# A change to a kernel

A Trainium2 kernel in raw Bass. Each change is traced through the code before it is run; then its result is given, and at the end why.

## The inputs

From the reference program:

~~~python
kernel_name = 'mk_adj_ffn_d1_adj_r2_e8e964'
~~~

The reference program's inputs, by name, type and shape:

~~~text
x: float32 [32, 256, 128]
adj: float32 [32, 256, 256]
nodemask: float32 [32, 256]
L0_gnn_W: float32 [128, 128]
L0_gnn_b: float32 [128]
L0_gnn_a1: float32 [128]
L0_gnn_a2: float32 [128]
L0_gnn_att_b: float32 []
L0_ffn_gate_w: float32 [128, 16]
L0_ffn_gate_b: float32 [16]
L0_ffn_w1: float32 [16, 128, 256]
L0_ffn_b1: float32 [16, 256]
L0_ffn_w2: float32 [16, 256, 128]
L0_ffn_b2: float32 [16, 128]
L0_ffn_gamma: float32 [128]
L0_ffn_beta: float32 [128]
~~~

## The kernel

This version passes the check below. Parts that the changes do not touch are left out, as marked.

~~~python
from contextlib import ExitStack
import concourse.bass as bass
from concourse import mybir
F32 = mybir.dt.float32
BF16 = mybir.dt.bfloat16
I32 = mybir.dt.int32
U32 = mybir.dt.uint32
ALU = mybir.AluOpType
ACT = mybir.ActivationFunctionType
AX = mybir.AxisListType.X
P = 128
D = 128
GRAPHS, NODES = 32, 256
TPG = NODES // P
PAIRS = GRAPHS // 2
RSQRT_BITS = 0x5F3759DF
GUESS_BITS = RSQRT_BITS - (1 << 30) - (1 << 22)
TPP = 2 * TPG
TILES = GRAPHS * TPG
TOKENS = GRAPHS * NODES
XCHUNKS = ((0, 4), (4, 8)) + tuple((lo, lo + 8) for lo in range(8, TILES, 8))
EARLY_X = 3
TPX = max(hi - lo for lo, hi in XCHUNKS)
EXPERTS, HID, TOPK = 16, 256, 2
assert EXPERTS == PAIRS
FC = HID // P
BT = 256
TPB = BT // P
ITEMS = TOKENS * TOPK
FULL = (ITEMS - EXPERTS * (BT - 1)) // BT + 1
TAILS = (ITEMS - FULL * BT) // P + EXPERTS - 1
UNITS = FULL + TAILS
AHEAD = FULL - TAILS
ORDER = tuple(range(AHEAD)) + tuple(b for i in range(TAILS) for b in (AHEAD + i, FULL + i))
IN_RING = 11
RING = 4
OUT_RING = 8
CAP = TOKENS + P
PAD_ROW = EXPERTS * CAP
RES, TO, WEIGHT = D, 2 * D, 2 * D + 1
RW = 2 * D + 2
HA = D + 2
W2_AT = TPG * HA
GT = 4
GROUPS = TILES // GT
CRING = 4
GOT_RING = 6
STORE_LAG = 3
CBANKS = 4
LOOP_FROM, LOOP_TO = 4, PAIRS - 2
SCATTERS = TPP * TOPK
EPS = 1e-5
def begun(turn, ago=1):
    return not isinstance(turn, int) or turn >= ago
def tiles_of(u):
    return TPB if ORDER[u] < FULL else 1
def sent(u, ring):
    return sum(tiles_of(v) for v in range(u % ring, u + 1, ring))
def valid(pair):
    return not isinstance(pair, int) or 0 <= pair < PAIRS
def build(nc, x, adj, nodemask, gnn_w, gnn_b, gnn_a1, gnn_a2, att_b, gate_w, gate_b, w1, w2, b1, b2, gamma, beta, out):
    ctx = ExitStack()
    with ctx:
        def sb(name, shape, dt=F32):
            return ctx.enter_context(nc.sbuf_tensor(name, shape, dt))
        def sem(name):
            return ctx.enter_context(nc.semaphore(name))
        sorted_x = nc.dram_tensor("sorted_x", (PAD_ROW + P, RW), F32, kind="Internal").ap()
        b2_even = nc.dram_tensor("b2_even", (EXPERTS, D), F32, kind="Internal").ap()
        token_y = nc.dram_tensor("token_y", (TOKENS * TOPK, D), F32, kind="Internal").ap()
        ident_aug = sb("ident_aug", [P, HA])
        ident = ident_aug[:, 0:P]
        before = sb("before", [P, P], BF16)
# ... lines 74 to 81 left out
        neg_half = sb("neg_half", [P, TPX])
        eps_t = sb("eps_t", [P, 1])
        w_raw = sb("w_raw", [D, D])
        w_less = sb("w_less", [D, D])
# ... lines 86 to 97 left out
        gate_aug = sb("gate_aug", [P, 2, EXPERTS])
        gamma_bc = sb("gamma_bc", [P, D])
        beta_bc = sb("beta_bc", [P, D])
        mask_t = sb("mask_t", [P, TILES])
# ... lines 102 to 128 left out
        chosen = sb("chosen", [P, TPP, EXPERTS], BF16)
        count = sb("count", [P, EXPERTS])
        row_of = sb("row_of", [P, TPP, EXPERTS])
        picked = sb("picked", [P, TPP, TOPK, EXPERTS])
        rows = sb("rows", [P, 2, TPP, TOPK], I32)
        cnt_i = sb("cnt_i", [P, 2, EXPERTS], I32)
        held = sb("held", [P, EXPERTS])
        nblk = sb("nblk", [P, 2, EXPERTS])
        last_blk = sb("last_blk", [P, 2, EXPERTS])
        taken = sb("taken", [P, EXPERTS])
        start_row = sb("start_row", [P, 2, EXPERTS])
        past = sb("past", [P, 2, EXPERTS])
        picks = sb("picks", [P, 2, 2, EXPERTS])
        blk = sb("blk", [P, 2, 6])
        entry = sb("entry", [P, 2, 2])
        tab = sb("tab", [1, 2 * P], I32)
        fill_row = sb("fill_row", [P, EXPERTS], I32)
        xb = sb("xb", [P, IN_RING, TPB, RW])
        w2_sb = sb("w2_sb", [P, EXPERTS, FC * D])
        w1_sb = sb("w1_sb", [P, IN_RING, HID])
        b1_sb = sb("b1_sb", [P, FC, EXPERTS])
        b2_bc = sb("b2_bc", [P, EXPERTS, D])
        xbT = sb("xbT", [P, RING, BT])
        hid = sb("hid", [P, RING, FC, BT])
        yb = sb("yb", [P, OUT_RING, TPB, D])
        w2_raw = w1_sb[:, 0:2, :]
        centre = hid[:, 0, 0, 0:P]
        b2_raw = hid[:, 1, 0, 0:EXPERTS]
        b2_less = hid[0:EXPERTS, 2, 0, 0:D]
        got = sb("got", [P, GOT_RING, GT, TOPK, D])
        squares = sb("squares", [P, 2, GT, D])
        rs3 = sb("rs3", [P, CRING, 3, GT])
        z = sb("z", [P, CRING, GT, D])
        psum = ctx.enter_context(nc.psum_tensor("psum", [P, 8, 512], F32))
        xT_ps, adjT_ps, h_ps, s1_ps, agg_ps, route_ps = (
            psum[:, 0, :], psum[:, 1:3, :], psum[:, 3, :], psum[:, 4, :], psum[:, 5:7, :], psum[:, 7, :])
        agg_v = agg_ps[:, :, 0:TPG * (D + 1)].rearrange("p g (t c) -> p g t c", c=D + 1)
        h_v = h_ps[:, 0:TPG * HA].rearrange("p (t c) -> p t c", c=HA)
        gate_v = route_ps[:, 0:TPP * EXPERTS].rearrange("p (t e) -> p t e", e=EXPERTS)
        rank_v = route_ps[:, TPP * EXPERTS:2 * TPP * EXPERTS].rearrange("p (t e) -> p t e", e=EXPERTS)
        total_v = route_ps[:, 2 * TPP * EXPERTS:(2 * TPP + 1) * EXPERTS]
        weights_in, consts_in, late_in = sem("weights_in"), sem("consts_in"), sem("late_in")
        w2_in = [sem(f"w2_in{p}") for p in range(2)]
        b2_ready, b2_kept = sem("b2_ready"), sem("b2_kept")
        const_done, gate_ready = sem("const_done"), sem("gate_ready")
        pool_step, dve_step = sem("pool_step"), sem("dve_step")
        setup_pe, setup_dve = sem("setup_pe"), sem("setup_dve")
        x_in = [sem(f"x_in{c}") for c in range(len(XCHUNKS))]
        adj_in_s = [sem(f"adj_in{p}") for p in range(2)]
        stats1, rstd1_done, xn_done = sem("stats1"), sem("rstd1_done"), sem("xn_done")
        xT_done, xT_copied = sem("xT_done"), sem("xT_copied")
        adjT_g, h_g, s1_done, h_sb_g, sig_g, att_g = (
            sem("adjT_g"), sem("h_g"), sem("s1_done"), sem("h_sb_g"), sem("sig_g"), sem("att_g"))
        agg_g, xmid_done = sem("agg_g"), sem("xmid_done")
        rstd2_done, xn2_done, xrow_done = sem("rstd2_done"), sem("xn2_done"), sem("xrow_done")
        x_kept = sem("x_kept")
        x2T_done, x2T_copied, gate_done = sem("x2T_done"), sem("x2T_copied"), sem("gate_done")
        chosen_done, rank_done, ranks_used, rows_done = (
            sem("chosen_done"), sem("rank_done"), sem("ranks_used"), sem("rows_done"))
        scattered = [sem(f"scattered{p}") for p in range(2)]
        fill_done, table_cols, table_ps, table_done, filled = (
            sem("fill_done"), sem("table_cols"), sem("table_ps"), sem("table_done"), sem("filled"))
        unit_in = [sem(f"unit_in{q}") for q in range(IN_RING)]
        w1_in = [sem(f"w1_in{q}") for q in range(IN_RING)]
        xbT_ps_done, xbT_done, l1_done, hid_done, l2_done, yb_done = (
            sem("xbT_ps_done"), sem("xbT_done"), sem("l1_done"), sem("hid_done"), sem("l2_done"), sem("yb_done"))
        yb_out = [sem(f"yb_out{q}") for q in range(OUT_RING)]
        b1_in, b2_in = sem("b1_in"), sem("b2_in")
        got_in = [sem(f"got_in{q}") for q in range(GOT_RING)]
        summed, squared, square_sums, std_done, z_done, res_done = (
            sem("summed"), sem("squared"), sem("square_sums"), sem("std_done"), sem("z_done"), sem("res_done"))
        res_out = [sem(f"res_out{q}") for q in range(CRING)]
        pool_passed, dve_passed, sp_passed = sem("pool_passed"), sem("dve_passed"), sem("sp_passed")
        def free_after(i, slot):
            return 16 * SCATTERS * ((i - slot) // 2)
        x_v = x.rearrange("g (p t) c -> p g (t c)", t=TPG)
        out_v = out.rearrange("g (p t) c -> p g (t c)", t=TPG)
        adj_v = adj.rearrange("g (p t) n -> g p (t n)", t=TPG)
        token_v = token_y.rearrange("(g p t k) c -> p g (t k c)", p=P, t=TPG, k=TOPK)
        block = ctx.enter_context(nc.Block())
        def load_x(engine, c):
            lo, hi = XCHUNKS[c]
            engine.dma_start(xmid[:, lo:hi, :].rearrange("p (g t) c -> p g (t c)", t=TPG), x_v[:, lo // TPG:hi // TPG, :]).then_inc(x_in[c], 16)
        def load_w1(engine, u):
            e = engine.value_load(tab[0:1, P + ORDER[u]:P + ORDER[u] + 1], min_val=0, max_val=EXPERTS - 1)
            engine.dma_start(w1_sb[:, u % IN_RING, :], w1[bass.ds(e, 1), :, :].rearrange("a p c -> p (a c)")
                             ).then_inc(w1_in[u % IN_RING], 16)
        @block.sync
        def _(sp):
            for dst, src in ((w_raw[:, :], gnn_w), (vec[:, 0:1], gnn_a1.rearrange("(p a) -> p a", a=1)),
                             (vec[:, 1:2], gnn_a2.rearrange("(p a) -> p a", a=1)),
                             (vec[:, 2:3], gnn_b.rearrange("(p a) -> p a", a=1)),
                             (h_bias[:, 0:D], gnn_b.rearrange("(a c) -> a c", a=1)),
                             (att_b_sb[:, :], att_b.rearrange("(a c) -> a c", a=1)), (b2_raw, b2)):
                sp.dma_start(dst, src).then_inc(weights_in, 16)
            sp.dma_start(mask_rows[:, :], nodemask).then_inc(consts_in, 16)
            def load_adj(i):
                for p in range(2):
                    if begun(i):
                        sp.wait_ge(adjT_g, 2 * i + p - 1)
                    sp.dma_start(adj_in[:, p, :, :].rearrange("p t n -> p (t n)"), adj_v[2 * i + p, :, :]).then_inc(adj_in_s[p], 16)
            def load_w2(e, slot):
                if begun(e, 2):
                    sp.wait_ge(h_g, 2 * e - 2)
                sp.dma_start(w2_raw[:, slot, :], w2[bass.ds(e, 1), :, :].rearrange("a p c -> p (a c)")
                             ).then_inc(w2_in[slot], 16)
            load_adj(0)
            for dst, src in ((gate_w_sb[:, :], gate_w), (gate_last[:, :], gate_w[D - 1, :].partition_broadcast(P)),
                             (gate_b_bc[:, :], gate_b.partition_broadcast(P)),
                             (gamma_bc[:, :], gamma.partition_broadcast(P)),
                             (beta_bc[:, :], beta.partition_broadcast(P))):
                sp.dma_start(dst, src).then_inc(late_in, 16)
# ... lines 241 to 262 left out
            def load_unit(u):
                q, n = u % IN_RING, tiles_of(u)
                row = sp.value_load(tab[0:1, ORDER[u]:ORDER[u] + 1], min_val=0, max_val=PAD_ROW + P - n * P)
                if u >= IN_RING:
                    v = u - IN_RING
                    sp.wait_ge(yb_out[v % OUT_RING], 16 * sent(v, OUT_RING))
                    sp.sem_inc(sp_passed, 1)
                sp.dma_start(xb[:, q, 0:n, :], sorted_x[bass.ds(row, n * P), :].rearrange("(p t) c -> p t c", t=n)
                             ).then_inc(unit_in[q], 16)
# ... lines 272 to 276 left out
            sp.sem_inc(sp_passed, 1)
            for u in range(UNITS):
                load_unit(u)
            for u in range(UNITS - OUT_RING, UNITS):
                sp.wait_ge(yb_out[u % OUT_RING], 16 * sent(u, OUT_RING))
            sp.sem_inc(sp_passed, 1)
            def load_group(g):
                q = g % GOT_RING
                if g >= GOT_RING:
                    sp.wait_ge(summed, g - GOT_RING + 1)
                sp.dma_start(got[:, q, :, :, :].rearrange("p (g t) k c -> p g (t k c)", t=TPG),
                             token_v[:, g * GT // TPG:(g + 1) * GT // TPG, :]).then_inc(got_in[q], 16)
            for g in range(GROUPS):
                load_group(g)
            for q in range(CRING):
                sp.wait_ge(res_out[q], 16 * GROUPS // CRING)
        @block.gpsimd
        def _(pool):
# ... lines 295 to 300 left out
            g.memset(neg_half[:, :], -0.5).then_inc(const_done, 1)
            g.memset(eps_t[:, :], EPS).then_inc(const_done, 1)
            g.memset(xnT[:, :], 1.0).then_inc(const_done, 1)
            g.memset(xn2T[:, :], 1.0).then_inc(const_done, 1)
# ... lines 305 to 311 left out
            for dst, pattern, base, by_partition in (
# ... lines 313 to 316 left out
                g.iota(dst, pattern=pattern, base=base, channel_multiplier=by_partition,
                       allow_small_or_imprecise_dtypes=True).then_inc(const_done, 1)
            def rstd1_of(c):
                lo, hi = XCHUNKS[c]
                pool.wait_ge(stats1, c + 1)
                g.tensor_scalar(rs1[:, lo:hi], mv1[:, lo:hi, 1], EPS, None, ALU.add).then_inc(pool_step, 1)
                g.tensor_scalar(shift1[:, 0, lo:hi], mv1[:, lo:hi, 0], -1.0, None, ALU.mult).then_inc(pool_step, 1)
                pool.wait_ge(pool_step, 3 + 3 * c + 2)
                g.tensor_tensor(rstd1[:, lo:hi], rs1[:, lo:hi], neg_half[:, 0:hi - lo], ALU.pow).then_inc(pool_step, 1)
                pool.wait_ge(pool_step, 3 + 3 * c + 3)
                g.tensor_tensor(shift1[:, 1, lo:hi], shift1[:, 0, lo:hi], rstd1[:, lo:hi], ALU.mult
                                ).then_inc(rstd1_done, (hi - lo) // TPP)
            def scatter(slot):
                for t in range(TPP):
                    for k in range(TOPK):
                        pool.indirect_dma_start(
                            sorted_x, bass.IndirectOffsetOnAxis(ap=rows[:, slot, t, k:k + 1], axis=0),
                            xrow[:, slot, k, t, :], None).then_inc(scattered[slot], 16)
            def turn(i, slot):
                pool.wait_ge(xrow_done, i + 1)
                pool.wait_ge(rows_done, i + 1)
                pool.sem_inc(pool_passed, 1)
                scatter(slot)
# ... lines 340 to 344 left out
            def send(u):
                q, h = u % IN_RING, u % OUT_RING
                pool.wait_ge(yb_done, u + 1)
                pool.sem_inc(pool_passed, 1)
                for t in range(tiles_of(u)):
                    pool.indirect_dma_start(
                        token_y, bass.IndirectOffsetOnAxis(ap=xb[:, q, t, TO:TO + 1].bitcast(I32), axis=0),
                        yb[:, h, t, :], None, bounds_check=ITEMS - 1, oob_is_err=False).then_inc(yb_out[h], 16)
            for u in range(UNITS):
                send(u)
            def finish(i):
                pool.wait_ge(z_done, i + 1)
                tiles = z[:, i % CRING, :, :]
                g.tensor_tensor(tiles, tiles, xmid[:, i * GT:(i + 1) * GT, :], ALU.add).then_inc(res_done, 1)
            for i in range(GROUPS):
                finish(i)
        @block.scalar
        def _(act):
            for c in range(EARLY_X):
                load_x(act, c)
            def norm1(i):
                act.wait_ge(rstd1_done, i + 1)
                if begun(i):
                    act.wait_ge(xT_done, i)
                for t in range(TPP):
                    tile = bass.ds(i * TPP + t, 1)
                    last = act.activation(xn[:, t, :], xmid[:, tile, :].rearrange("p a c -> p (a c)"), ACT.Identity,
                                          bias=shift1[:, 1, tile], scale=rstd1[:, tile])
                last.then_inc(xn_done, 1)
            def transposed2(i):
                act.wait_ge(x2T_done, i + 1)
                if begun(i):
                    act.wait_ge(gate_done, i)
                act.copy(xn2T[0:D - 1, :], xT_ps[0:D - 1, :]).then_inc(x2T_copied, 1)
            def keep(i, slot):
                if begun(i, 2):
                    act.wait_ge(scattered[slot], free_after(i, slot))
                act.copy(xrow[:, slot, :, :, TO].bitcast(I32), result_row[:, :, bass.ds(i * TPP, TPP)])
                act.copy(xrow[:, slot, 1, :, 0:D], xn2[:, :, :])
                act.copy(xrow[:, slot, 0, :, 0:2 * D].rearrange("p t (a c) -> p t a c", c=D),
                         xn2[:, :, None, :].broadcast_to([P, TPP, 2, D])).then_inc(x_kept, 1)
            def weigh(i, slot):
                act.wait_ge(chosen_done, i + 1)
                for k in range(TOPK):
                    last = act.activation(xrow[:, slot, k, :, WEIGHT], lead[:, :], ACT.Sigmoid, scale=1.0 - 2.0 * k)
                last.then_inc(xrow_done, 1)
            def transposed(i):
                act.wait_ge(xT_done, i + 1)
                if begun(i):
                    act.wait_ge(h_g, 2 * i)
                act.copy(xnT[0:D - 1, :], xT_ps[0:D - 1, :]).then_inc(xT_copied, 1)
            def keep_h(i, p, slot):
                act.wait_ge(h_g, 2 * i + p + 1)
                if begun(i, 2):
                    act.wait_ge(agg_g, 2 * i + p - 3)
                act.copy(h_sb[:, slot, p, :, :], h_v)
                act.copy(w2_sb[:, bass.ds(i, 1), p * D:(p + 1) * D].rearrange("p a c -> p (a c)"), h_ps[:, W2_AT:W2_AT + D]
                         ).then_inc(h_sb_g, 1)
            def sigmoids(i, slot):
                act.wait_ge(s1_done, i + 1)
                for p in range(2):
                    act.wait_ge(h_sb_g, 2 * i + p + 1)
                    if begun(i):
                        act.wait_ge(att_g, 2 * i + p - 1)
                    for t in range(TPG):
                        last = act.activation(sig[:, p, t, :], s1_ps[:, p * NODES:(p + 1) * NODES], ACT.Sigmoid,
                                              bias=h_sb[:, slot, p, t, HA - 1:HA])
                    last.then_inc(sig_g, 1)
            def norm2(i):
                act.wait_ge(rstd2_done, i + 1)
                if begun(i):
                    act.wait_ge(x2T_done, i)
                    act.wait_ge(x_kept, i)
                for t in range(TPP):
                    last = act.activation(xn2[:, t, :], xmid[:, bass.ds(i * TPP + t, 1), :].rearrange("p a c -> p (a c)"),
                                          ACT.Identity, bias=rs2[:, 1, t:t + 1], scale=rs2[:, 0, t:t + 1])
                last.then_inc(xn2_done, 1)
            def turn(m, slot):
# ... lines 423 to 439 left out
            act.wait_ge(const_done, 16)
            act.activation(warm[:, :], eps_t[:, :], ACT.Sigmoid)
            norm1(0)
            transposed(0)
            for m in range(-1, LOOP_FROM):
                turn(m, m % 2)
            with act.Fori(0, (LOOP_TO - LOOP_FROM) // 2) as j:
                for s in range(2):
                    turn(LOOP_FROM + 2 * j + s, (LOOP_FROM + s) % 2)
            for m in range(LOOP_TO, PAIRS + 2):
                turn(m, m % 2)
            act.wait_ge(fill_done, 1)
            for e in range(1, EXPERTS, 2):
                row = act.value_load(fill_row[0:1, e:e + 1], min_val=0, max_val=PAD_ROW - P)
                act.dma_start(sorted_x[bass.ds(row, P), :], pad_rows[:, :]).then_inc(filled, 16)
            def relu(u):
                n = tiles_of(u) * P
                e = bass.ds(act.value_load(tab[0:1, P + ORDER[u]:P + ORDER[u] + 1], min_val=0, max_val=EXPERTS - 1), 1)
                act.wait_ge(l1_done, u + 1)
                if u >= RING:
                    act.wait_ge(l2_done, u - RING + 1)
                for c in range(FC):
                    last = act.activation(hid[:, u % RING, c, 0:n], psum[:, 2 + u % 2, c * BT:c * BT + n], ACT.Relu,
                                          bias=b1_sb[:, c, e])
                last.then_inc(hid_done, 1)
            act.wait_ge(table_done, 1)
            act.wait_ge(b1_in, 16)
            for u in range(UNITS):
                relu(u)
                if u + IN_RING < UNITS:
                    load_w1(act, u + IN_RING)
            def square(g):
                act.wait_ge(summed, g + 1)
                if g >= 2:
                    act.wait_ge(square_sums, g - 1)
                act.activation(squares[:, g % 2, :, :].rearrange("p t c -> p (t c)"), psum[:, g % CBANKS, :], ACT.Square
                               ).then_inc(squared, 1)
            def deviation(g):
                q = g % CRING
                act.wait_ge(square_sums, g + 1)
                act.activation(rs3[:, q, 1, :], rs3[:, q, 0, :], ACT.Sqrt, bias=eps_t[:, :], scale=1.0 / D).then_inc(std_done, 1)
            def store_group(g):
                q = g % CRING
                act.wait_ge(res_done, g + 1)
                act.dma_start(out_v[:, g * GT // TPG:(g + 1) * GT // TPG, :],
                              z[:, q, :, :].rearrange("p (g t) c -> p g (t c)", t=TPG)).then_inc(res_out[q], 16)
            act.activation(warm[:, :], eps_t[:, :], ACT.Sqrt)
            for g in range(GROUPS + 1):
                if g < GROUPS:
                    square(g)
                if g:
                    deviation(g - 1)
                if g >= STORE_LAG:
                    store_group(g - STORE_LAG)
            for g in range(GROUPS + 1 - STORE_LAG, GROUPS):
                store_group(g)
        @block.vector
        def _(dve):
            v = nc.vector
            steps = [0]
            def step(instruction):
                instruction.then_inc(dve_step, 1)
                steps[0] = steps[0] + 1
                return steps[0]
            def setup_weights():
                dve.wait_ge(weights_in, 16 * 7)
                v.tensor_copy(a1_bc[:, :], vec[:, 0:1].broadcast_to([P, P])).then_inc(setup_dve, 1)
                v.tensor_tensor(vec[:, 3:4], vec[:, 0:1], vec[:, 1:2], ALU.add).then_inc(setup_dve, 1)
                v.tensor_scalar(w_less[:, :], w_raw[:, :], w_raw[:, D - 1:D], None, ALU.subtract).then_inc(setup_dve, 1)
                v.memset(h_bias[:, D:D + 1], 1.0).then_inc(setup_dve, 1)
                v.memset(e_last[:, 0:P - 1], 0.0).then_inc(setup_dve, 1)
                v.memset(e_last[:, P - 1:P], 1.0).then_inc(setup_dve, 1)
                dve.wait_ge(const_done, 16)
                v.tensor_copy(ident_aug[:, D + 1:D + 2], vec[:, 1:2]).then_inc(setup_dve, 1)
                v.tensor_scalar(centre, ident[:, :], -1.0 / D, None, ALU.add).then_inc(setup_dve, 1)
                step(v.tensor_copy(count[:, :], first_row[:, :]))
            def setup_projection():
                dve.wait_ge(setup_pe, 1)
                v.tensor_tensor(h_bias[:, D + 1:D + 2], psum[0:1, 3, 0:1], att_b_sb[:, :], ALU.add
                                ).then_inc(setup_dve, 1)
                dve.wait_ge(setup_pe, 2)
                n = step(v.tensor_copy(mask_t[:, :].rearrange("p (g t) -> p t g", t=TPG),
                                       psum[:, 1, 0:TILES].rearrange("p (t g) -> p t g", t=TPG)))
                v.tensor_copy(u1_bc[:, :], psum[:, 2, 0:P]).then_inc(setup_dve, 1)
                dve.wait_ge(setup_pe, 3)
                v.tensor_copy(w_aug[:, :], psum[:, 0, 0:HA]).then_inc(setup_dve, 1)
                dve.wait_ge(dve_step, n)
                step(v.tensor_tensor(mask_sq[:, :], mask_t[:, :], mask_t[:, :], ALU.mult))
                dve.wait_ge(setup_pe, 4)
                v.tensor_copy(b2_less, psum[0:EXPERTS, 7, 0:D]).then_inc(b2_ready, 1)
            def setup_gate():
                dve.wait_ge(late_in, 16 * 5)
                n = step(v.tensor_tensor(gate_aug[:, 0, :], gate_w_sb[:, :], gate_last[:, :], ALU.subtract))
                dve.wait_ge(dve_step, n)
                v.scalar_tensor_tensor(out=gate_aug[:, 1, :], in0=gate_b_bc[:, :], scalar=ident[:, D - 1:D],
                                       in1=gate_aug[:, 0, :], op0=ALU.mult, op1=ALU.add).then_inc(gate_ready, 1)
            def stats_of(c):
                lo, hi = XCHUNKS[c]
                dve.wait_ge(x_in[c], 16)
                if c:
                    dve.wait_ge(stats1, c)
                for t in range(lo, hi):
                    n = step(v.bn_stats(st1[:, t - lo, :], xmid[:, t, :]))
                dve.wait_ge(dve_step, n)
                for t in range(lo, hi):
                    last = v.bn_aggr(mv1[:, t, :], st1[:, t - lo, :])
                last.then_inc(stats1, 1)
            def attend(i, p, t):
                if t == 0:
                    dve.wait_ge(adjT_g, 2 * i + p + 1)
                    dve.wait_ge(sig_g, 2 * i + p + 1)
                last = v.scalar_tensor_tensor(
                    out=att[:, p, t, :], in0=adjT_ps[:, p, t * NODES:(t + 1) * NODES],
                    scalar=mask_t[:, bass.ds((2 * i + p) * TPG + t, 1)], in1=sig[:, p, t, :], op0=ALU.mult, op1=ALU.mult)
                if t == TPG - 1:
                    last.then_inc(att_g, 1)
            def by_graph(cols, i):
                return cols[:, bass.ds(i * TPP, TPP)].rearrange("p (g t) -> p g t", t=TPG)
            def row_numbers(i):
                dve.wait_ge(rank_done, i + 1)
                return step(v.tensor_tensor(row_of[:, :, :], rank_v, count[:, None, :].broadcast_to([P, TPP, EXPERTS]),
                                            ALU.add))
            def pick(n):
                dve.wait_ge(dve_step, n)
                v.tensor_tensor(count[:, :], count[:, :], total_v, ALU.add).then_inc(ranks_used, 1)
                return step(v.tensor_tensor(picked[:, :, :, :], onehot[:, :, :, :],
                                            row_of[:, :, None, :].broadcast_to([P, TPP, TOPK, EXPERTS]), ALU.mult))
            def place(i, slot, n):
                if begun(i, 2):
                    dve.wait_ge(scattered[slot], free_after(i, slot))
                dve.wait_ge(dve_step, n)
                with nc.allow_low_precision(reason="whole numbers below 2**24 are summed in float32, then stored as int32"):
                    v.tensor_reduce(rows[:, slot, :, :], picked[:, :, :, :], axis=AX, op=ALU.add).then_inc(rows_done, 1)
            def residual_and_place(m, slot):
                i, res, put, now = m - 1, valid(m - 1), valid(m - 3), valid(m)
# ... lines 575 to 624 left out
            def half_bits(n):
                dve.wait_ge(dve_step, n)
                return step(v.tensor_scalar(bits[:, 0, :], var_eps[:, :].bitcast(I32), 1, None, ALU.arith_shift_right))
            def first_guess(n):
                dve.wait_ge(dve_step, n)
                return step(v.tensor_scalar(bits[:, 1, :], bits[:, 0, :], -1.0, float(GUESS_BITS), ALU.mult, ALU.add))
            guesses = [bits[:, 1, :].bitcast(F32), newton[:, 2, :], newton[:, 3, :], rs2[:, 0, :]]
            def square(k, n):
                dve.wait_ge(dve_step, n)
                return step(v.tensor_tensor(newton[:, 0, :], guesses[k], guesses[k], ALU.mult))
            def times_variance(n):
                dve.wait_ge(dve_step, n)
                return step(v.tensor_tensor(newton[:, 1, :], newton[:, 0, :], var_eps[:, :], ALU.mult))
            def better_guess(k, n):
                dve.wait_ge(dve_step, n)
                return step(v.scalar_tensor_tensor(out=guesses[k + 1], in0=newton[:, 1, :], scalar=1.5, in1=guesses[k],
                                                   op0=ALU.add, op1=ALU.mult))
            def shift2(n):
                dve.wait_ge(dve_step, n)
                v.scalar_tensor_tensor(out=rs2[:, 1, :], in0=mv2[:, :, 0], scalar=-1.0, in1=rs2[:, 0, :],
                                       op0=ALU.mult, op1=ALU.mult).then_inc(rstd2_done, 1)
            def largest(i):
                dve.wait_ge(gate_done, i + 1)
                dve.sem_inc(dve_passed, 1)
                for t in range(TPP):
                    n = step(v.max(m8[:, t, :], gate_v[:, t, :]))
                return n
            def which(i, n):
                dve.wait_ge(dve_step, n)
                dve.sem_inc(dve_passed, 1)
                for t in range(TPP):
                    n = step(v.max_index(i8[:, t, :], m8[:, t, :], gate_v[:, t, :]))
                if begun(i):
                    dve.wait_ge(xrow_done, i)
                v.tensor_tensor(lead[:, :], m8[:, :, 0], m8[:, :, 1], ALU.subtract)
                return n
            def one_hot(n):
                dve.wait_ge(dve_step, n)
                return step(v.tensor_tensor(
                    onehot[:, :, :, :],
                    i8[:, :, 0:TOPK].rearrange("p t (k a) -> p t k a", a=1).broadcast_to([P, TPP, TOPK, EXPERTS]),
                    iota_e[:, None, None, :].broadcast_to([P, TPP, TOPK, EXPERTS]), ALU.is_equal))
            def choose(n):
                dve.wait_ge(dve_step, n)
                v.tensor_tensor(chosen[:, :, :], onehot[:, :, 0, :], onehot[:, :, 1, :], ALU.add).then_inc(chosen_done, 1)
# ... lines 670 to 697 left out
            def turn(m, slot):
                residual_and_place(m, 1 - slot)
                norm_and_route(m, variance_and_attention(m))
# ... lines 701 to 743 left out
            dve.wait_ge(dve_step, n)
            n = step(v.tensor_scalar(taken[:, :], picks[:, 1, 0, :], 0.0, float(BT), ALU.max, ALU.mult))
            dve.wait_ge(dve_step, n)
            step(v.tensor_copy(start_row[:, 0, :], first_row[:, :]))
# ... lines 748 to 755 left out
            dve.wait_ge(dve_step, n)
            n = step(v.tensor_tensor_scan(last_blk[:, 1, :], ones_f[:, 0:EXPERTS], nblk[:, 1, :], 0.0, ALU.mult, ALU.add))
            dve.wait_ge(dve_step, n)
            n = step(v.tensor_tensor(past[:, :, :], last_blk[:, :, :],
                                     unit_of[:, :, None].broadcast_to([P, 2, EXPERTS]), ALU.is_le))
            dve.wait_ge(dve_step, n)
            step(v.tensor_reduce(blk[:, :, 0], past[:, :, :], axis=AX, op=ALU.add))
            n = step(v.tensor_tensor(picks[:, :, 0, :], past[:, :, :], nblk[:, :, :], ALU.mult))
            dve.wait_ge(dve_step, n)
            n = step(v.tensor_reduce(blk[:, :, 1], picks[:, :, 0, :], axis=AX, op=ALU.add))
            n = step(v.tensor_tensor(picks[:, :, 1, :], iota_e[:, None, :].broadcast_to([P, 2, EXPERTS]),
                                     blk[:, :, 0:1].broadcast_to([P, 2, EXPERTS]), ALU.is_equal))
            dve.wait_ge(dve_step, n)
            n = step(v.tensor_tensor(picks[:, :, 0, :], picks[:, :, 1, :], start_row[:, :, :], ALU.mult))
            dve.wait_ge(dve_step, n)
            step(v.tensor_reduce(blk[:, :, 2], picks[:, :, 0, :], axis=AX, op=ALU.add))
            step(v.tensor_tensor(blk[:, :, 3], unit_of[:, :], blk[:, :, 1], ALU.subtract))
            step(v.tensor_scalar(blk[:, :, 4], blk[:, :, 0], float(EXPERTS), None, ALU.is_lt))
            n = step(v.tensor_scalar(entry[:, :, 1], blk[:, :, 0], float(EXPERTS - 1), None, ALU.min))
            dve.wait_ge(dve_step, n)
            n = step(v.tensor_tensor(blk[:, :, 5], blk[:, :, 3], blk[:, :, 4], ALU.mult))
            dve.wait_ge(dve_step, n)
            n = step(v.scalar_tensor_tensor(out=blk[:, 0, 3:4], in0=blk[:, 0, 5:6], scalar=float(BT), in1=blk[:, 0, 2:3],
                                            op0=ALU.mult, op1=ALU.add))
            n = step(v.scalar_tensor_tensor(out=blk[:, 1, 3:4], in0=blk[:, 1, 5:6], scalar=float(P), in1=blk[:, 1, 2:3],
                                            op0=ALU.mult, op1=ALU.add))
            dve.wait_ge(dve_step, n)
            n = step(v.tensor_scalar(blk[:, :, 1], blk[:, :, 4], -float(PAD_ROW), float(PAD_ROW), ALU.mult, ALU.add))
            dve.wait_ge(dve_step, n)
            step(v.tensor_tensor(entry[:, :, 0], blk[:, :, 3], blk[:, :, 1], ALU.add))
# ... lines 786 to 789 left out
            v.scalar_tensor_tensor(out=blk[:, 1, 0:2], in0=blk[:, 0, 1:3], scalar=blk[:, 0, 0:1], in1=entry[:, 0, :],
                                   op0=ALU.mult, op1=ALU.add).then_inc(table_cols, 1)
            dve.wait_ge(table_ps, 1)
            v.tensor_copy(tab[:, :], psum[0:1, 0, 0:2 * P]).then_inc(table_done, 1)
            def unit_x(u):
                n = tiles_of(u) * P
                dve.wait_ge(xbT_ps_done, u + 1)
                if u >= RING:
                    dve.wait_ge(l1_done, u - RING + 1)
                v.tensor_copy(xbT[:, u % RING, 0:n], psum[:, u % 2, 0:n]).then_inc(xbT_done, 1)
            def unit_y(u):
                q, h, n = u % IN_RING, u % OUT_RING, tiles_of(u)
                e = bass.ds(dve.value_load(tab[0:1, P + ORDER[u]:P + ORDER[u] + 1], min_val=0, max_val=EXPERTS - 1), 1)
                if u >= OUT_RING:
                    dve.wait_ge(yb_out[h], 16 * sent(u - OUT_RING, OUT_RING))
                dve.wait_ge(l2_done, u + 1)
                s = step(v.tensor_tensor(
                    yb[:, h, 0:n, :], psum[:, 4 + u % 2, 0:n * D].rearrange("p (t c) -> p t c", c=D),
                    b2_bc[:, e, :].broadcast_to([P, n, D]), ALU.add))
                dve.wait_ge(dve_step, s)
                for t in range(n):
                    last = v.scalar_tensor_tensor(out=yb[:, h, t, :], in0=yb[:, h, t, :],
                                                  scalar=xb[:, q, t, WEIGHT:WEIGHT + 1],
                                                  in1=xb[:, q, t, RES:RES + D], op0=ALU.mult, op1=ALU.add)
                last.then_inc(yb_done, 1)
            def add_beta(k):
                tiles = xmid[:, bass.ds(k * GT, GT), :]
                v.tensor_tensor(tiles, tiles, beta_bc[:, None, :].broadcast_to([P, GT, D]), ALU.add)
            dve.wait_ge(table_done, 1)
            dve.wait_ge(b2_in, 16)
            for u in range(UNITS + 2):
                if u < UNITS:
                    unit_x(u)
                if u >= 2:
                    unit_y(u - 2)
                if u % 3 == 2 and u // 3 < GROUPS:
                    add_beta(u // 3)
            def add_squares(g):
                dve.wait_ge(squared, g + 1)
                if g >= CRING:
                    dve.wait_ge(std_done, g - CRING + 1)
                v.tensor_reduce(rs3[:, g % CRING, 0, :], squares[:, g % 2, :, :], axis=AX, op=ALU.add).then_inc(square_sums, 1)
            def scale(g):
                q = g % CRING
                dve.wait_ge(std_done, g + 1)
                n = step(v.reciprocal(rs3[:, q, 2, :], rs3[:, q, 1, :]))
                dve.wait_ge(dve_step, n)
                if g >= CRING:
                    dve.wait_ge(res_out[q], 16 * (g // CRING))
                for t in range(GT):
                    last = v.scalar_tensor_tensor(out=z[:, q, t, :], in0=psum[:, g % CBANKS, t * D:(t + 1) * D],
                                                  scalar=rs3[:, q, 2, t:t + 1], in1=gamma_bc[:, :], op0=ALU.mult, op1=ALU.mult)
                last.then_inc(z_done, 1)
            for g in range(GROUPS + 1):
                if g < GROUPS:
                    add_squares(g)
                if g:
                    scale(g - 1)
        @block.tensor
        def _(pe):
            mm, tr = nc.tensor.matmul, nc.tensor.transpose
            pe.wait_ge(const_done, 16)
            pe.wait_ge(setup_dve, 8)
            mm(psum[0:1, 3, 0:1], vec[:, 2:3], vec[:, 3:4], start=True, stop=True).then_inc(setup_pe, 1)
            mm(psum[:, 2, 0:P], w_less[:, :], a1_bc[:, :], start=True, stop=True)
            pe.wait_ge(consts_in, 16)
            for t in range(TPG):
                last = tr(psum[:, 1, t * GRAPHS:(t + 1) * GRAPHS], mask_rows[:, :].rearrange("g (p t) -> g p t", t=TPG)[:, :, t],
                          ident[0:GRAPHS, 0:GRAPHS])
            last.then_inc(setup_pe, 1)
            mm(psum[:, 0, 0:HA], w_less[:, :], ident_aug[:, :], start=True, stop=False)
            pe.wait_ge(setup_dve, 9)
            mm(psum[:, 0, 0:HA], e_last[:, :], h_bias[:, :], start=False, stop=True).then_inc(setup_pe, 1)
            mm(psum[0:EXPERTS, 7, 0:D], b2_raw, centre, start=True, stop=True).then_inc(setup_pe, 1)
            pe.wait_ge(setup_dve, 11)
            def transpose_x(i):
                pe.wait_ge(xn_done, i + 1)
                if begun(i, 4):
                    pe.wait_ge(x2T_copied, i - 3)
                for t in range(TPP):
                    last = tr(xT_ps[:, t * P:(t + 1) * P], xn[:, t, :], ident[:, :])
                last.then_inc(xT_done, 1)
            def transpose_adj(i):
                for p in range(2):
                    pe.wait_ge(adj_in_s[p], 16 * (i + 1))
                    if begun(i):
                        pe.wait_ge(att_g, 2 * i + p - 1)
                    for jt in range(TPG):
                        for it in range(TPG):
                            last = tr(adjT_ps[:, p, jt * NODES + it * P:jt * NODES + (it + 1) * P],
                                      adj_in[:, p, it, :].rearrange("p (j u) -> p j u", u=TPG)[:, :, jt], ident[:, :])
                    last.then_inc(adjT_g, 1)
            def project(i, p, slot):
                if p == 0:
                    pe.wait_ge(xT_copied, i + 1)
                if begun(i) or p:
                    pe.wait_ge(h_sb_g, 2 * i + p)
                for t in range(TPG):
                    c = (p * TPG + t) * P
                    mm(h_v[:, t, :], xnT[:, c:c + P], w_aug[:, :], start=True, stop=True)
                if p == 0:
                    pe.wait_ge(w2_in[slot], 16 * ((i - slot) // 2 + 1))
                mm(h_ps[:, W2_AT:W2_AT + D], w2_raw[:, slot, p * P:(p + 1) * P], centre, start=True, stop=True).then_inc(h_g, 1)
            def project_s1(i):
                if begun(i):
                    pe.wait_ge(sig_g, 2 * i)
                mm(s1_ps, u1_bc[:, :], xnT[:, :], start=True, stop=True).then_inc(s1_done, 1)
            def aggregate(i, slot):
                if begun(i):
                    pe.wait_ge(xmid_done, i)
                for p in range(2):
                    pe.wait_ge(h_sb_g, 2 * i + p + 1)
                    pe.wait_ge(att_g, 2 * i + p + 1)
                    for it in range(TPG):
                        for jt in range(TPG):
                            last = mm(agg_v[:, p, it, :], att[:, p, jt, it * P:(it + 1) * P], h_sb[:, slot, p, jt, 0:D + 1],
                                      start=(jt == 0), stop=(jt == TPG - 1))
                    last.then_inc(agg_g, 1)
            def transpose_x2(i, fronts):
                pe.wait_ge(xn2_done, i + 1)
                pe.wait_ge(xT_copied, fronts)
                for t in range(TPP):
                    last = tr(xT_ps[:, t * P:(t + 1) * P], xn2[:, t, :], ident[:, :])
                last.then_inc(x2T_done, 1)
            def gate(i):
                if not begun(i):
                    pe.wait_ge(gate_ready, 1)
                pe.wait_ge(x2T_copied, i + 1)
                if begun(i):
                    pe.wait_ge(ranks_used, i)
                for t in range(TPP):
                    last = mm(gate_v[:, t, :], xn2T[:, t * P:(t + 1) * P], gate_aug[:, 1, :], start=True, stop=True)
                last.then_inc(gate_done, 1)
            def rank(i):
                pe.wait_ge(chosen_done, i + 1)
                for t in range(TPP):
                    for s in range(t):
                        mm(rank_v[:, t, :], ones[:, :], chosen[:, s, :], start=(s == 0), stop=False)
                    mm(rank_v[:, t, :], before[:, :], chosen[:, t, :], start=(t == 0), stop=True)
                for t in range(TPP):
                    last = mm(total_v, ones[:, :], chosen[:, t, :], start=(t == 0), stop=(t == TPP - 1))
                last.then_inc(rank_done, 1)
            def turn(m, slot):
# ... lines 933 to 958 left out
            pe.wait_ge(table_cols, 1)
            mm(psum[0:1, 0, 0:P], blk[:, 1, 0:1], ident[:, :], start=True, stop=True)
            mm(psum[0:1, 0, P:2 * P], blk[:, 1, 1:2], ident[:, :], start=True, stop=True).then_inc(table_ps, 1)
            pe.wait_ge(table_done, 1)
            def turn_x(u):
                q = u % IN_RING
                pe.wait_ge(unit_in[q], 16 * (u // IN_RING + 1))
                if u >= 2:
                    pe.wait_ge(xbT_done, u - 1)
                for t in range(tiles_of(u)):
                    last = tr(psum[:, u % 2, t * P:(t + 1) * P], xb[:, q, t, 0:D], ident[:, :])
                last.then_inc(xbT_ps_done, 1)
            def layer1(u):
                n = tiles_of(u) * P
                pe.wait_ge(xbT_done, u + 1)
                pe.wait_ge(w1_in[u % IN_RING], 16 * (u // IN_RING + 1))
                if u >= 2:
                    pe.wait_ge(hid_done, u - 1)
                for c in range(FC):
                    last = mm(psum[:, 2 + u % 2, c * BT:c * BT + n],
                              w1_sb[:, u % IN_RING, c * P:(c + 1) * P], xbT[:, u % RING, 0:n],
                              start=True, stop=True)
                last.then_inc(l1_done, 1)
            def layer2(u, e):
                pe.wait_ge(hid_done, u + 1)
                if u >= 2:
                    pe.wait_ge(yb_done, u - 1)
                for t in range(tiles_of(u)):
                    for c in range(FC):
                        last = mm(psum[:, 4 + u % 2, t * D:(t + 1) * D], hid[:, u % RING, c, t * P:(t + 1) * P],
                                  w2_sb[:, e, c * D:(c + 1) * D].rearrange("p a c -> p (a c)"),
                                  start=(c == 0), stop=(c == FC - 1))
                last.then_inc(l2_done, 1)
            def expert_of(u):
                return bass.ds(pe.value_load(tab[0:1, P + ORDER[u]:P + ORDER[u] + 1], min_val=0, max_val=EXPERTS - 1), 1)
            pe.wait_ge(h_sb_g, 2 * PAIRS)
            e1 = e2 = None
            for u in range(UNITS + 2):
                e0 = expert_of(u) if u < UNITS else None
                if u < UNITS:
                    turn_x(u)
                if 1 <= u <= UNITS:
                    layer1(u - 1)
                if u >= 2:
                    layer2(u - 2, e2)
                e1, e2 = e0, e1
            def add_pair(g):
                q, bank = g % GOT_RING, g % CBANKS
                pe.wait_ge(got_in[q], 16 * (g // GOT_RING + 1))
                if g >= CBANKS:
                    pe.wait_ge(z_done, g - CBANKS + 1)
                y_v = psum[:, bank, :].rearrange("p (t c) -> p t c", c=D)
                mm(y_v, ident[:, :], got[:, q, :, 0, :], start=True, stop=False)
                mm(y_v, ident[:, :], got[:, q, :, 1, :], start=False, stop=True).then_inc(summed, 1)
            for g in range(GROUPS):
                add_pair(g)
def kernel(x, adj, nodemask, L0_gnn_W, L0_gnn_b, L0_gnn_a1, L0_gnn_a2, L0_gnn_att_b, L0_ffn_gate_w, L0_ffn_gate_b,
           L0_ffn_w1, L0_ffn_b1, L0_ffn_w2, L0_ffn_b2, L0_ffn_gamma, L0_ffn_beta):
    import numpy as np
    import concourse.bacc as bacc
    from concourse.bass_utils import run_bass_kernel_spmd
    w1, w2 = np.asarray(L0_ffn_w1), np.asarray(L0_ffn_w2)
    w2 = w2.transpose(0, 2, 1)
    b1 = np.asarray(L0_ffn_b1).reshape(EXPERTS, FC, P).transpose(2, 1, 0)
    arrays = dict(
        x=x, adj=adj, nodemask=nodemask, gnn_w=L0_gnn_W, gnn_b=L0_gnn_b, gnn_a1=L0_gnn_a1, gnn_a2=L0_gnn_a2,
        att_b=np.asarray(L0_gnn_att_b).reshape(1), gate_w=L0_ffn_gate_w, gate_b=L0_ffn_gate_b, w1=w1, w2=w2,
        b1=b1, b2=np.asarray(L0_ffn_b2).T,
        gamma=L0_ffn_gamma, beta=L0_ffn_beta)
    arrays = {f"{name}_dram": np.ascontiguousarray(a) for name, a in arrays.items()}
    nc = bacc.Bacc("TRN2", target_bir_lowering=False, num_devices=1)
    args = [nc.dram_tensor(name, a.shape, F32, kind="ExternalInput").ap() for name, a in arrays.items()]
    out = nc.dram_tensor("out_dram", (GRAPHS, NODES, D), F32, kind="ExternalOutput").ap()
    build(nc, *args, out)
    return run_bass_kernel_spmd(nc, [arrays], core_ids=[0]).results[0]["out_dram"]
~~~

## The check

Each version is built for the chip and then run in the instruction-level simulator with its race detector on. The run must end, and the outputs must be finite and agree with the reference within bounds. A version can fail by a data race, a semaphore race, a deadlock, NaN or inf, wrong values, a read of memory that it has not written, or a refusal by the build. The simulator fills memory that was never written with NaN and refuses most reads of bytes that still belong to an earlier tile. The race detector takes semaphore waits and drains, with what follows from them, as order. Queue order serves between TensorE's matmuls and transposes, except in the row-tile case below; on another engine it does not order a compute instruction's write after an earlier compute instruction's read, whatever the distance. It also counts as data races, when nothing orders them, two engines on one PSUM bank and 32-partition quadrant, reads included; two matmuls from different row tiles of one tiling mode into one bank and quadrant; and two Pool instructions in which different Q7 cores both read or both write the same 16 partitions, the cores being counted from each operand's start partition. A wait on an engine's compute instruction covers its earlier compute instructions. Most reads of SBUF or PSUM bytes last written under another tensor's name are refused, padding included.

## Change 1, to the kernel above

~~~diff
--- before.py
+++ after.py
@@ -156,8 +156,8 @@
         b2_raw = hid[:, 1, 0, 0:EXPERTS]
         b2_less = hid[0:EXPERTS, 2, 0, 0:D]
         got = sb("got", [P, GOT_RING, GT, TOPK, D])
-        squares = sb("squares", [P, 2, GT, D])
-        rs3 = sb("rs3", [P, CRING, 3, GT])
+        squares = sb("squares", [P, 2, D])
+        rs3 = sb("rs3", [P, CRING, 2, GT])
         z = sb("z", [P, CRING, GT, D])
         psum = ctx.enter_context(nc.psum_tensor("psum", [P, 8, 512], F32))
         xT_ps, adjT_ps, h_ps, s1_ps, agg_ps, route_ps = (
@@ -167,6 +167,8 @@
         gate_v = route_ps[:, 0:TPP * EXPERTS].rearrange("p (t e) -> p t e", e=EXPERTS)
         rank_v = route_ps[:, TPP * EXPERTS:2 * TPP * EXPERTS].rearrange("p (t e) -> p t e", e=EXPERTS)
         total_v = route_ps[:, 2 * TPP * EXPERTS:(2 * TPP + 1) * EXPERTS]
+        sums_v = psum[:, CBANKS + 2, 0:CRING * GT].rearrange("p (q t) -> p q t", t=GT)
+        hold_ps = psum[:, CBANKS + 3, :]
         weights_in, consts_in, late_in = sem("weights_in"), sem("consts_in"), sem("late_in")
         w2_in = [sem(f"w2_in{p}") for p in range(2)]
         b2_ready, b2_kept = sem("b2_ready"), sem("b2_kept")
@@ -195,8 +197,8 @@
         yb_out = [sem(f"yb_out{q}") for q in range(OUT_RING)]
         b1_in, b2_in = sem("b1_in"), sem("b2_in")
         got_in = [sem(f"got_in{q}") for q in range(GOT_RING)]
-        summed, squared, square_sums, std_done, z_done, res_done = (
-            sem("summed"), sem("squared"), sem("square_sums"), sem("std_done"), sem("z_done"), sem("res_done"))
+        summed, square_sums, std_done, z_done, res_done = (
+            sem("summed"), sem("square_sums"), sem("std_done"), sem("z_done"), sem("res_done"))
         res_out = [sem(f"res_out{q}") for q in range(CRING)]
         pool_passed, dve_passed, sp_passed = sem("pool_passed"), sem("dve_passed"), sem("sp_passed")
         def free_after(i, slot):
@@ -470,14 +472,18 @@
                     load_w1(act, u + IN_RING)
             def square(g):
                 act.wait_ge(summed, g + 1)
-                if g >= 2:
-                    act.wait_ge(square_sums, g - 1)
-                act.activation(squares[:, g % 2, :, :].rearrange("p t c -> p (t c)"), psum[:, g % CBANKS, :], ACT.Square
-                               ).then_inc(squared, 1)
+                for t in range(GT):
+                    n = g * GT + t
+                    if n >= 2:
+                        act.wait_ge(square_sums, n - 1)
+                    act.activation(squares[:, t % 2, :], psum[:, g % CBANKS, t * D:(t + 1) * D], ACT.Square,
+                                   accum_out=sums_v[:, g % CRING, t:t + 1]).then_inc(square_sums, 1)
             def deviation(g):
                 q = g % CRING
-                act.wait_ge(square_sums, g + 1)
-                act.activation(rs3[:, q, 1, :], rs3[:, q, 0, :], ACT.Sqrt, bias=eps_t[:, :], scale=1.0 / D).then_inc(std_done, 1)
+                act.wait_ge(square_sums, (g + 1) * GT)
+                if g >= CRING:
+                    act.wait_ge(z_done, g - CRING + 1)
+                act.activation(rs3[:, q, 0, :], sums_v[:, q, :], ACT.Sqrt, bias=eps_t[:, :], scale=1.0 / D).then_inc(std_done, 1)
             def store_group(g):
                 q = g % CRING
                 act.wait_ge(res_done, g + 1)
@@ -824,27 +830,19 @@
                     unit_y(u - 2)
                 if u % 3 == 2 and u // 3 < GROUPS:
                     add_beta(u // 3)
-            def add_squares(g):
-                dve.wait_ge(squared, g + 1)
-                if g >= CRING:
-                    dve.wait_ge(std_done, g - CRING + 1)
-                v.tensor_reduce(rs3[:, g % CRING, 0, :], squares[:, g % 2, :, :], axis=AX, op=ALU.add).then_inc(square_sums, 1)
             def scale(g):
                 q = g % CRING
                 dve.wait_ge(std_done, g + 1)
-                n = step(v.reciprocal(rs3[:, q, 2, :], rs3[:, q, 1, :]))
+                n = step(v.reciprocal(rs3[:, q, 1, :], rs3[:, q, 0, :]))
                 dve.wait_ge(dve_step, n)
                 if g >= CRING:
                     dve.wait_ge(res_out[q], 16 * (g // CRING))
                 for t in range(GT):
                     last = v.scalar_tensor_tensor(out=z[:, q, t, :], in0=psum[:, g % CBANKS, t * D:(t + 1) * D],
-                                                  scalar=rs3[:, q, 2, t:t + 1], in1=gamma_bc[:, :], op0=ALU.mult, op1=ALU.mult)
+                                                  scalar=rs3[:, q, 1, t:t + 1], in1=gamma_bc[:, :], op0=ALU.mult, op1=ALU.mult)
                 last.then_inc(z_done, 1)
-            for g in range(GROUPS + 1):
-                if g < GROUPS:
-                    add_squares(g)
-                if g:
-                    scale(g - 1)
+            for g in range(GROUPS):
+                scale(g)
         @block.tensor
         def _(pe):
             mm, tr = nc.tensor.matmul, nc.tensor.transpose
@@ -1010,6 +1008,13 @@
                 y_v = psum[:, bank, :].rearrange("p (t c) -> p t c", c=D)
                 mm(y_v, ident[:, :], got[:, q, :, 0, :], start=True, stop=False)
                 mm(y_v, ident[:, :], got[:, q, :, 1, :], start=False, stop=True).then_inc(summed, 1)
+            def hold_clock(n):
+                for _ in range(n):
+                    mm(hold_ps, ident[:, :], w2_sb[:, 0:2, :].rearrange("p e c -> p (e c)"), start=True, stop=True)
+            for u in range(UNITS - OUT_RING, UNITS):
+                pe.wait_ge(yb_out[u % OUT_RING], 16 * sent(u, OUT_RING))
+                hold_clock(tiles_of(u))
+            hold_clock(2)
             for g in range(GROUPS):
                 add_pair(g)
 def kernel(x, adj, nodemask, L0_gnn_W, L0_gnn_b, L0_gnn_a1, L0_gnn_a2, L0_gnn_att_b, L0_ffn_gate_w, L0_ffn_gate_b,
~~~

### Trace

1. The hunks, in order.
   - `squares` becomes `[P, 2, D]`, and `rs3` becomes `[P, CRING, 2, GT]`.
   - New views: `sums_v` is bank 6, columns 0 to 15 (CRING*GT = 16). `hold_ps` is all of bank 7.
   - The semaphore `squared` goes. `square_sums` stays, now incremented by ScalarE.
   - `square(g)` becomes four activations with `accum_out` into `sums_v`, and `deviation(g)` reads `sums_v` and waits for `z_done`.
   - `add_squares` goes. `scale` uses rs3 indices 0 and 1, and its loop runs g = 0 to 15.
   - TensorE gets `hold_clock`, eight waits on `yb_out`, and 14 or so unread matmuls before `add_pair`.

2. Space and shapes. `squares` shrinks from 1024 to 256 floats per partition and `rs3` from 48 to 32, so SBUF does not grow. GROUPS = 64/4 = 16. `squares[:, t % 2, :]` and `psum[:, g % 4, t*D:(t+1)*D]` are both [128, 128], and `sums_v[:, q, t:t+1]` is [128, 1]. The Sqrt takes [128, 4] in and out. The last index used in `rs3` is 1, within size 2. All printed uses of the removed index 2 were rewritten, and no printed line still names `squared`.

3. Is the new accumulator destination legal? ScalarE writes fp32 sums to PSUM. The Trainium skill's PSUM page lets ScalarE write PSUM with 4-byte dtypes, and its activation-table page says SBUF or PSUM operands and the accumulator output work whichever table is read. Those lines support the access, though they do not single out an accumulator destination in PSUM. Each activation sums its own 128 squares, so the value is that of the former `tensor_reduce` up to rounding.

4. `squares` slots. Let n = 4g + t, slot t % 2 = n % 2. At n = 0 and 1 there is no wait and both slots are fresh. At n = 2 the wait is `square_sums` ≥ 1, so activation 0 is complete. At n = 30 the wait is 29, which covers 0 to 28, the previous writer of slot 0. At n = 63 the wait is 62, covering 61. Write after write is ordered every time. Nothing reads `squares` any more. The only incrementer is ScalarE, by one per activation, so a count has one meaning. The total is 64.

5. Does `deviation` read finished sums? It waits for `square_sums` ≥ (g+1)*4: 4 at g = 0, 32 at g = 7, 64 at g = 15. Those four activations were issued before it by the same engine, `square(g)` standing one turn ahead in the loop. For g = 15 the turn g = 16 issues only `deviation(15)`. The read is closed by the wait and not by queue order.

6. Can `square(4)` overwrite `sums_v[:, 0, :]` while `deviation(0)` still reads it? ScalarE queue order does not settle this in the check. The chain is: `square(4)` waits for `summed` ≥ 5; `add_pair(4)` waits for `z_done` ≥ 1; `scale(0)` waits for `std_done` ≥ 1, which `deviation(0)` increments. So the read is finished. For g = 15 the same chain gives `summed` 16, `z_done` 12, `std_done` 12, which covers `deviation(11)`. Closed by `pe.wait_ge(z_done, g - CBANKS + 1)`, with CBANKS equal to CRING.

7. `rs3`. `deviation(4)` writes index 0 of slot 0, last read by the reciprocal of `scale(0)`; the new line waits for `z_done` ≥ 1, which is after that reciprocal. The reciprocal of `scale(4)` writes index 1, last read by the four multiplies of `scale(0)` on VectorE. It waits for `std_done` ≥ 5, and `deviation(4)` itself waited for `z_done` ≥ 1, so those reads are ordered too. Inside `scale`, `dve_step` n still stands between reciprocal and use.

8. Banks 0 to 3. `scale(g)` reads bank g % 4 only after `std_done` g+1, which follows all four squares of g. `square(g+4)` needs `summed` g+5, and so `z_done` g+1. Hence ScalarE and VectorE are never in one bank together, and `add_pair(g+4)` writes only after both readers.

9. Bank 6 in the tail phase: `layer2` uses banks 4 and 5, `layer1` 2 and 3, `turn_x` 0 and 1. Earlier, bank 6 held half of `agg_ps` (banks 5 and 6). TensorE wrote that before its unit phase. The VectorE code that reads aggregation is in `residual_and_place`, partly left out, but all of it precedes the table code, whose `table_done` ScalarE waited for. `square(0)` additionally waits for `summed`. Both the sums' writer and their reader are ScalarE. No other engine meets bank 6 there.

10. Bank 7. `hold_clock` writes it. The earlier users are `gate_v`, `rank_v`, `total_v` and the `b2_less` source; the VectorE readers precede `table_cols`, which TensorE waited for. Later nothing reads bank 7. `hold_ps` is [128, 512], one bank, and the moving operand `w2_sb[:, 0:2, :]` is 2*256 = 512 columns, contiguous. `w2_sb` was written by ScalarE in `keep_h`, and `pe.wait_ge(h_sb_g, 2 * PAIRS)` covers all of it. Repeated matmuls into one bank use the same full row tile, so TensorE queue order serves.

11. The `yb_out` waits on TensorE. FULL = 49, TAILS = 45, UNITS = 94, so u runs 86 to 93. For u = 86, slot 6 has eleven two-tile units, 22 tiles, wait 352. For u = 87, slot 7 has eleven one-tile units, wait 176. For u = 91, slot 3 contains unit 3 with two tiles, 2 + 11 = 13, wait 208. These are the totals each slot ever reaches, so every DMA must have landed and no later increment exists to meet the wait in its place.
   Could they stall? `send` needs `yb_done`, which needs `l2_done`; all of `layer2` is issued before these waits. SP already waits for the same totals before `load_group`, so `add_pair` gains no new prerequisite. The hold matmuls number 4*2 + 4*1 + 2 = 14.

12. Deadlock in the final loops. `square(4)` needs `scale(0)`, which needs `deviation(0)`, issued at turn 1. `store_group(0)` at turn 3 needs `scale(0)` and `finish(0)`. `scale(4)` needs `res_out[0]` ≥ 16 from that store, before `deviation(4)` at turn 5. `deviation(4)` needs only `scale(0)`. At the end, `store_group(13..15)` follow `deviation(15)`. `load_group` still advances on `summed`. No cycle forms.

13. What went with `add_squares`? Its wait on `squared` and its `std_done` ring wait protected a `rs3` column that no longer exists. `add_beta` to `finish` is still covered by `z_done`, a later VectorE instruction. VectorE's read of `psum` is still after `summed` through ScalarE's wait and `std_done`.

14. Weighing: no fault was found. The riskiest new access is the reuse of `sums_v` columns after four groups, closed by `add_pair`'s `z_done` wait through `std_done`. The remaining doubt is the accumulator output placed in PSUM, which the PSUM write rule allows as fp32. The forecast is a pass.

Verdict before the run: it passes the check (chance of passing: 84 in 100).

### Result

The version passed the check. It also gave the right result on a Trainium2 chip.

## Why change 1 passed

A near version failed with a data race:

~~~text
PsumBankConflict: PSUM bank conflict (core 0): DVE READ(psum) and the earlier PE WRITE(psum) both use PSUM bank 5, partitions 0-31, and nothing orders them: the earlier instruction is PE instruction #1416 and engine DVE is only synchronized with PE instructions through #1410.
Prior Instruction I-14438 :  PE Matmult wait:S[yb_out1]>=208 out=[dt.float32@psum_set+2560:[[4096, 128], [1, 512]]] in=[dt.float32@w2_sb_set:[[4096, 128], [1, 512]], dt.float32@ident_aug_set:[[130, 128], [1, 128]]] start_tensor_calc=True stop_tensor_calc=True tile_size=(128, 128) tile_position=(0, 0) 
[cut]
~~~

From that version to this one:

~~~diff
--- before.py
+++ after.py
@@ -168,6 +168,6 @@
         rank_v = route_ps[:, TPP * EXPERTS:2 * TPP * EXPERTS].rearrange("p (t e) -> p t e", e=EXPERTS)
         total_v = route_ps[:, 2 * TPP * EXPERTS:(2 * TPP + 1) * EXPERTS]
-        sums_v = psum[:, CBANKS, 0:CRING * GT].rearrange("p (q t) -> p q t", t=GT)
-        hold_ps = psum[:, CBANKS + 1, :]
+        sums_v = psum[:, CBANKS + 2, 0:CRING * GT].rearrange("p (q t) -> p q t", t=GT)
+        hold_ps = psum[:, CBANKS + 3, :]
         weights_in, consts_in, late_in = sem("weights_in"), sem("consts_in"), sem("late_in")
         w2_in = [sem(f"w2_in{p}") for p in range(2)]
~~~

The easiest place to break was the bank of the new matmuls. `hold_clock` is issued right after the last `layer2`, while VectorE may still be reading that result: `unit_y(u)` reads `psum[:, 4 + u % 2, ...]`. The `yb_out` waits on TensorE come one at a time, from unit 86, so the early ones do not cover `unit_y(93)`, which reads bank 5.

The near version had `hold_ps = psum[:, CBANKS + 1, :]`, bank 5 (the message's offset 2560 = 5*512). The named write waits for `yb_out1` at 208, the total of slot 1 and so the wait for unit 89. It proves only that units through 89 left VectorE. The blamed read is that of `unit_y(93)`: `layer2(93)` had already waited for `yb_done` ≥ 92, so no other VectorE read of bank 5 was open. The named write is the sixth hold matmul (2+1+2+1) after the last `layer2` matmul, which fits #1410 and #1416.

`hold_ps = psum[:, CBANKS + 3, :]` puts the writes in bank 7, whose routing reads on VectorE end before `table_cols`, for which TensorE waits. The units use banks 0 to 5, `add_pair` banks 0 to 3. The deciding rule, that two engines on one bank and quadrant must be ordered, comes from the message, and the Trainium skill's PSUM page agrees. `sums_v` moved from bank 4 to 6; its first write follows `summed`, issued after all eight waits.

The trace in hindsight. The forecast was right. Step 10 decided it: bank 7 has only earlier readers, closed by `pe.wait_ge(table_cols, 1)`. Step 9 supplied the other half by listing banks 0 to 5 as those of the units.

No step that carries the verdict proved false, but three remarks were wrong in detail, without effect on it. In step 5, turn 16 issues `store_group(13)` as well as `deviation(15)`. In step 12, `deviation(4)` also waits for `square_sums` ≥ 20. In step 13, the old wait on `squared` ordered the reduction's read of `squares`; only the `std_done` ring wait protected a `rs3` column. Recounted: UNITS = 49 + 45 = 94, slot totals 352, 176 and 208, 14 hold matmuls, and the 64 increments of `square_sums`.

Step 11 showed the waits cannot stall, but did not say that the first ones leave later `unit_y` reads open; the bank choice carries that risk. Step 9 rested partly on the left-out `residual_and_place` for the old bank 6 readers. The passes in simulator and on chip settle step 3's doubt: an fp32 accumulator output in PSUM is accepted and gave the right result.

To carry over. When matmuls whose result nobody reads are added between two phases, check that their PSUM bank has no reader on another engine still pending from the phase before, and for each wait in front of them count which units it really covers.
